# A change to a kernel

A Trainium2 kernel in raw Bass. Each change is traced through the code before it is run; then its result is given, and at the end why.

## The inputs

From the reference program:

~~~python
kernel_name = 'mk_audio_tower_d1_tok_audfeat256_r4_a49ae5'
~~~

The reference program's inputs, by name, type and shape:

~~~text
x: float32 [32, 4, 250]
L0_tok_W1: float32 [64, 4]
L0_tok_b1: float32 [64]
L0_tok_W2: float32 [64, 64]
L0_tok_b2: float32 [64]
L0_tok_W3: float32 [64, 4]
L0_tok_b3: float32 [64]
L0_tok_W4: float32 [64, 64]
L0_tok_b4: float32 [64]
L0_attn_e: float32 [4, 512, 64]
L0_attn_p: float32 [512, 64]
L0_attn_ln_scale: float32 [64]
L0_attn_W_q: float32 [8, 64, 64]
L0_attn_W_k: float32 [8, 64, 64]
L0_attn_W_v: float32 [8, 64, 64]
L0_attn_W_o: float32 [64, 512]
L0_attn_gamma: float32 [1, 8, 1, 1]
L0_ffn_gate_w: float32 [64, 16]
L0_ffn_gate_b: float32 [16]
L0_ffn_w1: float32 [16, 64, 128]
L0_ffn_b1: float32 [16, 128]
L0_ffn_w2: float32 [16, 128, 64]
L0_ffn_b2: float32 [16, 64]
L0_ffn_gamma: float32 [64]
L0_ffn_beta: float32 [64]
~~~

## The kernel

This version passes the check below. Parts that the changes do not touch are left out, as marked.

~~~python
from contextlib import ExitStack
import numpy as np
import concourse.bass as bass
from concourse import mybir
ALU = mybir.AluOpType
ACT = mybir.ActivationFunctionType
AX = mybir.AxisListType
F32 = mybir.dt.float32
F32R = mybir.dt.float32r
BF16 = mybir.dt.bfloat16
ds = bass.ds
B, D_IN, L = 32, 4, 250
D = 64
H = 8
E = 16
F = 128
G = 16
R = 128 // E
STEPS = 8
T = L // 2
PAIRS = B // 2
C = 2 * L
CH = 4
NCHUNK = PAIRS * CH
LANES = 4
ROUNDS = 2
LP = PAIRS // (ROUNDS * LANES)
EPS = 1e-5
BIG = 3.0e38
PARTS = 3
XROWS = PARTS * PARTS * D_IN
AROWS = XROWS + PARTS
HALF = 64
XK = HALF + AROWS
ONES2 = 1.0019378662109375
Q_ROW, ONE_ROW, K_ROW, S_ROWS = 64, 80, 96, 112
GW_LO = 32
W_ROWS = 96
C_IDENT, C_SEL = 0, 128
C_W1, C_W2, C_MS1, C_MS2, C_MG = 256, 257, 258, 259, 260
C_IND = 261
C_COLS = C_IND + H
def constants():
    c = np.zeros((128, C_COLS), np.float32)
    c[:, C_IDENT:C_IDENT + 128] = np.eye(128)
    for half in (0, HALF):
        for part in range(1, PARTS):
            rows = slice(half + part * PARTS * D_IN, half + (part + 1) * PARTS * D_IN)
            for r in (rows, half + XROWS + part):
                c[r, C_W1] = -1.0
                c[r, C_W2] = -1.0 if part == 2 else 0.0
    c[64:, C_MS1] = -1.0
    c[Q_ROW + H:Q_ROW + 2 * H, C_MS2] = -1.0
# ... lines 54 to 63 left out
def build(nc, cst, xin, xparts, aw1, aw2, cw1, cw2, w24, wqT, wkT, wvT, woT, wq, wk, gam, lns,
          gw, gb, w1, b1, w2, b2, fg, fb, out):
    with ExitStack() as ctx:
        def sb(name, shape, dt=F32):
            return ctx.enter_context(nc.sbuf_tensor(name, shape, dt))
        def sem(name):
            return ctx.enter_context(nc.semaphore(name))
        def f32(ap):
            return ap.bitcast(F32)
        bank = [ctx.enter_context(nc.psum_tensor(f"bank{i}", [128, 512], F32)) for i in range(8)]
# ... lines 74 to 91 left out
        g2 = sb("g2", [128, H])
        gneg = sb("gneg", [128, H])
        cap_lo, cap_hi = sb("cap_lo", [128, H]), sb("cap_hi", [128, H])
        spare, spare2 = sb("spare", [T, 1]), sb("spare2", [T, 1])
        mhalf, eps = sb("mhalf", [T, CH]), sb("eps", [T, CH])
        h_all = sb("h_all", [T, NCHUNK, D])
        stats, aggr = sb("stats", [T, CH, 6]), sb("aggr", [T, CH, 2])
        inv = sb("inv", [T, 8, CH])
        hc, z, z2 = sb("hc", [T, CH, D]), sb("z", [T, CH, D]), sb("z2", [T, CH, D])
        xn = sb("xn", [T, CH, 2, D])
        rnd1, rnd2 = sb("rnd1", [128, C], F32R), sb("rnd2", [128, C], F32R)
        s1 = [sb(f"s1_{j}", [128, C], F32R) for j in range(2)]
        m2 = [sb(f"m2_{j}", [S_ROWS, H, C], F32R) for j in range(2)]
        qk = sb("qk", [T, CH, 2, H])
        qkw = sb("qkw", [T, CH, S_ROWS])
        lg = sb("lg", [T, 8, CH, E])
        top = sb("top", [T, 12, CH])
        desc = sb("desc", [T, E])
        wtok = sb("wtok", [T, CH, W_ROWS])
        def phase(*tensors):
            with ExitStack() as scope:
                return [[scope.enter_context(nc.sbuf_tensor(f"{name}{j}", shape, dt)) for j in range(n)]
                        for name, n, shape, dt in tensors]
        st_a, st_b, sh0, sh1, miu, (xa,), (xw,), (x_in,), (x_res,), (x_part,), (wqv_sb,), (wko_sb,), (wraw,), (w1raw,), \
            (awt,), (awr,) = phase(
            ("st_a", LANES, [128, 2, L + 1], F32), ("st_b", LANES, [128, 2, L + 1], F32),
            ("sh0_", LANES, [128, 2, L], F32), ("sh1_", LANES, [128, 2, L], F32), ("miu", LANES, [128, C], F32),
            ("xa", 1, [128, PAIRS * C], BF16), ("xw", 1, [128, PAIRS // 2 * C], BF16),
            ("x_in", 1, [128, 2, L], F32), ("x_res", 1, [128, 2, L], F32), ("x_part", 1, [128, 2, PARTS, L], BF16),
            ("wqv_sb", 1, [128, H, 128], F32), ("wko_sb", 1, [128, H, 64], F32),
            ("wraw", 1, [128, 4, H * D], F32), ("w1raw", 1, [128, G, 128], F32),
            ("awt", 1, [XK, 3, 2, D], F32), ("awr", 1, [XK, 2, 2, D], BF16))
        hn_all = sb("hn_all", [T, NCHUNK, D])
        lgt = sb("lgt", [W_ROWS, C])
        wt = [sb(f"wt{j}", [4 * E, C], F32R) for j in range(2)]
        m1, s2, u_sb, sq, sq2, prob, y_att = phase(
            ("m1_", 2, [128, H, C], F32R), ("s2_", 2, [S_ROWS, C], F32R), ("u", 2, [T, CH, H * D], F32), ("sq", 2, [T, H, D], F32),
            ("sq2_", 2, [T, H, D // 2], F32),
            ("prob", 4, [T, 2, L], F32), ("y_att", 2, [128, L], F32))
        relu_sb, gated, (y_moe,), (yt,), (yt2,), (stats2,), (aggr2,), (inv2,), (yz,), (res,), wb = phase(
            ("relu", 4, [128, C], F32), ("gated", 8, [128, C], F32), ("y_moe", 1, [128, C], F32),
            ("yt", 1, [T, CH, D], F32), ("yt2_", 1, [T, CH, D], F32), ("stats2_", 1, [T, CH, 6], F32), ("aggr2_", 1, [T, CH, 2], F32),
            ("inv2_", 1, [T, 4, CH], F32), ("yz", 1, [T, 4, CH, D], F32), ("res", 1, [T, CH, D], F32),
            ("wb", 2, [128, C], F32))
        ld_w, ld_a, ld_b = sem("ld_w"), sem("ld_a"), sem("ld_b")
        s_prep = sem("s_prep")
        s_prepg = sem("s_prepg")
        s_wprod = sem("s_wprod")
        a_xin, a_split, a_scr = sem("a_xin"), sem("a_split"), sem("a_scr")
        a_xa = [sem(f"a_xa{i}") for i in range(ROUNDS)]
        a_xw = [sem(f"a_xw{i}") for i in range(ROUNDS)]
        a_mm, a_sa, a_sb, a_c, a_miu, a_t, a_h = (
            [sem(f"{n}{j}") for j in range(LANES)] for n in ("a_mm", "a_sa", "a_sb", "a_c", "a_miu", "a_t", "a_h"))
        b_ln, b_inv, b_hc, b_z, b_xn, b_sum = (sem(n) for n in ("b_ln", "b_inv", "b_hc", "b_z", "b_xn", "b_sum"))
        b_xt, b_rnd, b_s1 = sem("b_xt"), sem("b_rnd"), sem("b_s1")
        b_pj, b_ev, b_red, b_gl = (sem(n) for n in ("b_pj", "b_ev", "b_red", "b_gl"))
        b_dup = [sem(f"b_dup{u}") for u in range(4)]
        b_qkw, b_qt, b_rnd2, b_s2, b_row = (sem(n) for n in ("b_qkw", "b_qt", "b_rnd2", "b_s2", "b_row"))
        b_sc, b_exp, b_cap, b_pv = sem("b_sc"), sem("b_exp"), sem("b_cap"), sem("b_pv")
        b_y, b_f, b_half, b_res = sem("b_y"), sem("b_f"), sem("b_half"), sem("b_res")
        c_ln, c_inv, c_hc, c_hn, c_xn = (sem(n) for n in ("c_ln", "c_inv", "c_hc", "c_hn", "c_xn"))
        c_xt, c_rnd, c_s1, c_lgt, c_lgs, c_lg = (sem(n) for n in ("c_xt", "c_rnd", "c_s1", "c_lgt", "c_lgs", "c_lg"))
        c_lsum, c_gate, c_e, c_wtt, c_rndw, c_wt = (sem(n) for n in ("c_lsum", "c_gate", "c_e", "c_wtt", "c_rndw", "c_wt"))
        c_up, c_wb, c_wbs, c_relu, c_gated, c_gatep, c_dn = (
            sem(n) for n in ("c_up", "c_wb", "c_wbs", "c_relu", "c_gated", "c_gatep", "c_dn"))
        c_y, c_f, c_half, c_fin, c_pinv, c_gres, c_pout, c_out = (
            sem(n) for n in ("c_y", "c_f", "c_half", "c_fin", "c_pinv", "c_gres", "c_pout", "c_out"))
        def full(t):
            return t[tuple(slice(None) for _ in t.shape)]
        def wait(eng, s, value):
            if not (isinstance(value, int) and value <= 0):
                eng.wait_ge(s, value)
        W_LOADS = [(wqv_sb[0:64, :, :], wqT), (wko_sb[0:64, :, :], wkT),
                   (wqv_sb[64:128, :, :], wvT), (wko_sb[64:128, :, :], woT)]
        A_LOADS = [(c_sb, cst), (aw1_sb, aw1), (aw2_sb, aw2), (cw1_sb, cw1), (cw2_sb, cw2),
                   (w24_sb, w24), (gam_sb, gam)]
        B_LOADS = [(wraw[:, 0, :], wq), (wraw[:, 1, :], wk), (lns_sb, lns), (gwraw, gw), (gb_sb, gb),
                   (w1raw, w1), (b1_sb, b1), (w2_sb, w2), (b2raw, b2), (fg_sb, fg), (fb_sb, fb)]
        BODY_B = (3, PAIRS - 1)
        BODY_C = (3, PAIRS - 1)
        def steps(eng, step, body):
            first, last = body
            for p in range(first):
                step(p, p % 2, p >= 2, p >= 1, True, True)
            with eng.Fori(0, (last - first) // 2) as i:
                for k in range(2):
                    step(i * 2 + (first + k), (first + k) % 2, True, True, True, True)
            for p in range(last, PAIRS + 2):
                step(p, p % 2, p - 2 < PAIRS, p - 1 < PAIRS, p < PAIRS, p + 1 < PAIRS)
        def first_step(p):
            return isinstance(p, int) and p == 0
        def lane_out(j):
            return bank[2 * j + 1][0:T, :].rearrange("p (c a d) -> p a c d", c=CH, a=2)
        def tokens_a(j, i):
            return h_all[:, 2 * LANES * CH * i:2 * LANES * CH * (i + 1), :]\
                .rearrange("p (a k c) d -> p a k c d", a=2, k=LANES)[:, :, j, :, :]
        def is_g(k):
            return k >= 8 and k % 2 == 0
        def units(v):
            return range(0) if v == 0 else range(3 * (v - 1), 3 * v) if v < 3 else range(2 * v, 2 * v + 2)
        def wait_gated(eng, p, g):
            n_pool = sum(k <= g for k in POOL_GROUPS)
            if g in POOL_GROUPS:
                wait(eng, c_gatep, len(POOL_GROUPS) * p + n_pool)
            else:
                wait(eng, c_gated, (G - len(POOL_GROUPS)) * p + g + 1 - n_pool)
        def gate_group(eng, p, g, j, s_done):
            eng.wait_ge(c_relu, 16 * p + g + 1)
            if g in (0, POOL_GROUPS[0]):
                eng.wait_ge(c_wbs, p + 1)
            wait(eng, c_dn, 8 * p + g // 2 - 3)
            eng.tensor_tensor(gated[g % 8][:, :], relu_sb[g % 4][:, :], wb[j][:, :], ALU.mult).then_inc(s_done, 1)
# ... lines 204 to 213 left out
            def replicate(dst, half, rev, p0, n, s, d0):
                cols = slice(p0 * C, (p0 + n) * C)
                src = xparts[rev, :, :].rearrange("p (d c) -> (p d) c", d=D_IN)[:, cols]
                sp.dma_start(dst[half:half + XROWS, d0 * C:(d0 + n) * C],
                             src.unsqueeze(0).to_broadcast([PARTS, PARTS * D_IN, n * C])).then_inc(s, 16)
# ... lines 219 to 226 left out
            def duplicate(p, j, u):
                sp.wait_ge(b_ev, 16 * p + 9 + 2 * u)
                for a in range(2):
                    sp.dma_start(f32(m1[j][64 - 64 * a:128 - 64 * a, 2 * u + a, :]),
                                 f32(m1[j][64 * a:64 * a + 64, 2 * u + a, :])).then_inc(b_dup[u], 16)
            def step_b(p, j, old2, old, new, ln):
                if new:
                    duplicate(p, j, 0)
                    duplicate(p, j, 1)
                    sp.wait_ge(b_s2, p + 1)
                    wait(sp, b_sc, 16 * (p - 1))
                    for k in range(2):
                        sp.dma_start(f32(m2[j][ONE_ROW + k:ONE_ROW + k + 1, :, :]),
                                     f32(s2[j][Q_ROW + k * H:Q_ROW + (k + 1) * H, :])).then_inc(b_row, 16)
                    duplicate(p, j, 2)
                    duplicate(p, j, 3)
# ... lines 243 to 251 left out
            def done(ins):
                count[0] += 1
                ins.then_inc(s_prepg, 1)
                gp.wait_ge(s_prepg, count[0])
# ... lines 256 to 298 left out
            def wide(t):
                return t.unsqueeze(2).to_broadcast([T, CH, D])
            def centred(p, s_out):
                gp.tensor_tensor(hc[:, :, :], h_all[:, ds(p * CH, CH), :], wide(aggr[:, :, 0]), ALU.subtract)\
                    .then_inc(s_out, 1)
# ... lines 304 to 328 left out
            def step_b(p, j, old2, old, new, ln):
                if first_step(p):
                    b_scales(0)
                if new:
                    for k in range(8):
                        q = k % 2
                        gp.wait_ge(b_ev, 16 * p + k + 1)
                        wait(gp, b_red, 8 * p + k - 1)
                        gp.tensor_tensor(sq2[q][:, :, :], sq[q][:, :, 0:D // 2], sq[q][:, :, D // 2:D], ALU.add)\
                            .then_inc(b_sum, 1)
                    gp.wait_ge(b_red, 8 * p + 8)
                    wait(gp, b_qt, p)
                    gp.tensor_tensor(
                        qkw[:, :, Q_ROW:Q_ROW + 2 * H].rearrange("p c (a h) -> p c a h", a=2),
                        qk[:, :, 0, :].unsqueeze(2).to_broadcast([T, CH, 2, H]), gneg4, ALU.mult).then_inc(b_qkw, 1)
                    gp.tensor_tensor(
                        qkw[:, :, K_ROW:K_ROW + 2 * H].rearrange("p c (a h) -> p c a h", a=2),
                        qk[:, :, 1, :].unsqueeze(2).to_broadcast([T, CH, 2, H]), gneg4, ALU.mult).then_inc(b_qkw, 1)
                if ln:
                    b_scales(p + 1)
# ... lines 349 to 382 left out
            def step_c(p, j, old2, old, new, ln):
                if first_step(p):
                    c_scales(0)
                if ln:
                    c_scales(p + 1)
                if old:
                    for g in POOL_GROUPS:
                        gate_group(gp, p - 1, g, 1 - j, c_gatep)
                if old2:
                    c_result(p - 2)
            steps(gp, step_c, BODY_C)
        @block.scalar
        def _(act):
            act.wait_ge(a_xin, 16)
            for dst, src in W_LOADS:
                act.dma_start(full(dst), full(src)).then_inc(ld_w, 16)
            def evac(j, i, k):
                act.wait_ge(a_mm[j], i * STEPS + k + 1)
                ps = bank[2 * j][:, 0:C].rearrange("p (b l) -> p b l", b=2)
                if k < STEPS - 1:
                    act.activation(st_a[j][:, :, 1:L + 1], ps, ACT.Relu).then_inc(a_sa[j], 1)
                else:
                    wait(act, a_c[j], i)
                    act.activation(sh0[j][0:64, :, 1:L], ps[0:64, :, 0:L - 1], ACT.Relu)
                    act.activation(sh1[j][64:128, :, 0:L - 1], ps[64:128, :, L - 2::-1], ACT.Relu)\
                        .then_inc(a_sa[j], 1)
            def body_a(i):
                for k in range(STEPS):
                    for j in range(LANES):
                        evac(j, i, k)
                for j in range(0, LANES, 2):
                    act.wait_ge(a_c[j], i + 1)
                    wait(act, a_t[j], i)
                    act.activation(miu[j][:, :], bank[2 * j][:, 0:C], ACT.Relu).then_inc(a_miu[j], 1)
                for j in range(1, LANES, 2):
                    act.wait_ge(a_t[j], i + 1)
                    act.activation(tokens_a(j, i), lane_out(j), ACT.Copy).then_inc(a_h[j], 1)
            def round_b(p, j):
                act.wait_ge(b_xt, p + 1)
                wait(act, b_s1, p)
                act.activation(rnd1[:, :], bank[0][:, 0:C], ACT.Copy).then_inc(b_rnd, 1)
                if first_step(p):
                    act.wait_ge(s_prepg, PREP_G)
                wait(act, b_sc, 16 * (p - 1))
                act.activation(s2[j][0:64, :], bank[0][0:64, 0:C], ACT.Copy).then_inc(b_rnd, 1)
            act.wait_ge(s_prepg, PREP_GA)
            for i in range(ROUNDS):
                body_a(i)
            round_b(0, 0)
            def evac_y(p, b):
                act.wait_ge(b_pv, 8 * p + 4 * b + 4)
                wait(act, b_f, p)
                act.activation(y_att[b][:, :], bank[1][:, 0:L], ACT.Copy).then_inc(b_y, 1)
            def step_b(p, j, old2, old, new, ln):
                def exps(v, c):
                    n = 2 * v + c
                    act.wait_ge(b_sc, 16 * (p - 1) + n + 1)
                    wait(act, b_pv, 8 * (p - 1) + v - 1)
                    act.activation(prob[n % 4][:, :, :], bank[5 + n % 3][0:T, 0:C].rearrange("p (h l) -> p h l", h=2),
                                   ACT.Exp).then_inc(b_exp, 1)
                def unit(k):
                    src = bank[2 + k % 3]
                    act.wait_ge(b_pj, 16 * p + k + 1)
                    if is_g(k):
                        wait(act, b_sc, 16 * (p - 1))
                        for a in range(2):
                            last = act.activation(m1[j][64 * a:64 * a + 64, k - 8 + a, :],
                                                  src[64 * a:64 * a + 64, 0:C], ACT.Copy)
                        last.then_inc(b_ev, 1)
                    elif k < 8:
                        wait(act, b_sum, 8 * p + k - 1)
                        act.activation(sq[k % 2][:, :, :], src[0:T, :].rearrange("p (h d) -> p h d", h=H), ACT.Square)\
                            .then_inc(b_ev, 1)
                    else:
                        wait(act, b_pv, 8 * (p - 1))
                        act.activation(u_sb[j][:, (k - 8) // 2, :], src[0:T, :], ACT.Copy).then_inc(b_ev, 1)
                for v in range(8):
                    if new and v == 0 and not first_step(p):
                        round_b(p, j)
                    rest = list(units(v)) if new else []
                    for c in range(2):
                        if old:
                            exps(v, c)
                        if rest:
                            unit(rest.pop(0))
                    if v == 0 and old2:
                        evac_y(p - 2, 1)
                    if v == 4 and old:
                        evac_y(p - 1, 0)
                    for k in rest:
                        unit(k)
                    if new and v == 5:
                        act.wait_ge(b_qt, p + 1)
                        wait(act, b_s2, p)
                        act.activation(rnd2[64:S_ROWS, :], bank[0][64:S_ROWS, 0:C], ACT.Copy).then_inc(b_rnd2, 1)
                    if isinstance(p, int) and p == PAIRS:
                        start_c(v)
            def start_c(v):
                if v == 0:
                    round_c(0)
                else:
                    slot_c(0, 0, False, False, True, True, v - 1)
            def step_b_tail(p, j, old2, old, new, ln):
                if isinstance(p, int) and p == PAIRS + 1:
                    evac_y(p - 2, 1)
                else:
                    step_b(p, j, old2, old, new, ln)
            def round_c(p):
                act.wait_ge(c_xt, p + 1)
                wait(act, c_s1, p)
                act.activation(rnd1[:, :], bank[2][:, 0:C], ACT.Copy).then_inc(c_rnd, 1)
            def slot_c(p, j, old2, old, new, ln, v):
                def relu(g):
                    act.wait_ge(c_up, 16 * (p - 1) + g + 1)
                    wait_gated(act, *((p - 1, g - 4) if g >= 4 else (p - 2, g + 12)))
                    act.activation(relu_sb[g % 4][:, :], bank[4 + g % 4][:, 0:C], ACT.Relu,
                                   bias=b1_sb[:, g:g + 1]).then_inc(c_relu, 1)
                if old2 and v == 2:
                    act.wait_ge(c_dn, 8 * (p - 2) + 8)
                    wait(act, c_f, p - 2)
                    act.activation(y_moe[:, :], bank[1][:, 0:C], ACT.Copy).then_inc(c_y, 1)
                if old:
                    relu(2 * v)
                    relu(2 * v + 1)
                if old and v == 0:
                    act.wait_ge(c_wb, p)
                    for g in (POOL_GROUPS[-1], G - 1):
                        wait_gated(act, p - 3, g)
                    act.activation(wb[1 - j][:, :], bank[0][:, 0:C], ACT.Copy).then_inc(c_wbs, 1)
                if new and v == 0:
                    act.wait_ge(c_lgt, p + 1)
                    wait(act, c_lg, p)
                    act.activation(lgt[:, :], bank[2][0:W_ROWS, 0:C], ACT.Copy).then_inc(c_lgs, 1)
                if new and v == 4:
                    act.wait_ge(c_gate, GATE * p + GATE_D)
                    act.activation(top[:, 7, :], top[:, 6, :], ACT.Exp).then_inc(c_e, 1)
                if ln and v == 6:
                    round_c(p + 1)
                if new and v == 7:
                    act.wait_ge(c_wtt, p + 1)
                    wait(act, c_wt, p)
                    act.activation(rnd2[0:4 * E, :], bank[0][0:4 * E, 0:C], ACT.Copy).then_inc(c_rndw, 1)
            def step_c(p, j, old2, old, new, ln):
                if not first_step(p):
                    for v in range(8):
                        slot_c(p, j, old2, old, new, ln, v)
# ... lines 529 to 532 left out
        def _(dve):
            count = [0]
            def done(ins):
                count[0] += 1
                ins.then_inc(s_prep, 1)
                dve.wait_ge(s_prep, count[0])
# ... lines 539 to 558 left out
            def weights():
                dve.tensor_scalar(g2[:, :], gam_sb[:, :], 2.0, None, ALU.mult)
                dve.tensor_scalar(gneg[:, :], gam_sb[:, :], -1.0, None, ALU.mult)
                done(dve.tensor_scalar(cap_lo[:, :], gam_sb[:, :], 0.0, None, ALU.is_lt))
                done(dve.tensor_scalar(cap_hi[:, :], cap_lo[:, :], BIG, 1.0, ALU.mult, ALU.add))
                dve.wait_ge(s_wprod, 1)
                dve.tensor_tensor(wraw[:, 2, :].rearrange("p (h d) -> p h d", h=H),
                                  bank[6][:, :].rearrange("p (h d) -> p h d", h=H),
                                  g2[:, :].unsqueeze(2).to_broadcast([128, H, D]), ALU.mult)
                done(dve.tensor_copy(wraw[:, 3, :], bank[7][:, :]))
                assert count[0] == PREP_W
            def evac(j, i, k):
                dve.wait_ge(a_mm[j], i * STEPS + k + 1)
                ps = bank[2 * j + 1][:, 0:C].rearrange("p (b l) -> p b l", b=2)
                if k < STEPS - 1:
                    dve.tensor_scalar(st_b[j][:, :, 1:L + 1], ps, 0.0, None, ALU.max).then_inc(a_sb[j], 1)
                else:
                    wait(dve, a_c[j], i)
                    dve.tensor_scalar(sh1[j][0:64, :, 1:L], ps[0:64, :, 0:L - 1], 0.0, None, ALU.max)
                    dve.tensor_scalar(sh0[j][64:128, :, 0:L - 1], ps[64:128, :, L - 2::-1], 0.0, None, ALU.max)\
                        .then_inc(a_sb[j], 1)
# ... lines 580 to 593 left out
            def norm(p, s_ln):
                norm_stats(p, s_ln)
                norm_aggr(p, s_ln)
            def norm_stats(p, s_ln):
                for c in range(CH):
                    last = dve.bn_stats(stats[:, c, :], h_all[:, ds(p * CH + c, 1), :])
                last.then_inc(s_ln, 1)
            def norm_aggr(p, s_ln):
                dve.wait_ge(s_ln, 2 * p + 1)
                wait(dve, b_xn if s_ln is b_ln else c_hn, p)
                dve.memset(spare[:, :], 0.0)
                for c in range(CH):
                    last = dve.bn_aggr(aggr[:, c, :], stats[:, c, :])
                last.then_inc(s_ln, 1)
            def stack_b(p, j):
                dve.wait_ge(b_rnd, 2 * p + 2)
                wait(dve, b_sc, 16 * (p - 1))
                dve.scalar_tensor_tensor(s1[j][:, :], f32(rnd1[:, :]), c_sb[:, C_MS1:C_MS1 + 1],
                                         bank[0][:, 0:C], ALU.mult, ALU.add).then_inc(b_s1, 1)
            weights()
            dve.wait_ge(s_prepg, PREP_GA)
            for i in range(ROUNDS):
                body_a(i)
            stack_b(0, 0)
            for j in range(LANES):
                dve.wait_ge(a_h[j], ROUNDS)
            def residual(p, k):
                rows = h_all[:, ds(p * CH, CH), :]
                part = bank[0][0:T, :].rearrange("p (c a d) -> p c a d", c=CH, a=2)[:, :, k, :]
                if k == 0:
                    dve.wait_ge(b_f, p + 1)
                    dve.tensor_tensor(z2[:, :, :], part, rows, ALU.add).then_inc(b_half, 1)
                else:
                    dve.wait_ge(b_half, p + 1)
                    dve.tensor_tensor(rows, part, z2[:, :, :], ALU.add).then_inc(b_res, 1)
            def step_b(p, j, old2, old, new, ln):
                def caps(v, c):
                    n = 2 * v + c
                    dve.wait_ge(b_exp, 16 * (p - 1) + n + 1)
                    for hh in range(2):
                        h = (2 * v + hh) % H
                        part = prob[n % 4][:, hh, :]
                        last = dve.tensor_scalar(part, part, cap_hi[0:T, h:h + 1], cap_lo[0:T, h:h + 1],
                                                 ALU.min, ALU.max)
                    last.then_inc(b_cap, 1)
                def unit(k):
                    if 2 <= k < 10:
                        n = k - 2
                        if n == 0:
                            wait(dve, b_qkw, 2 * p)
                        dve.wait_ge(b_sum, 8 * p + n + 1)
                        dve.tensor_reduce(qk[:, n // 2, n % 2, :], sq2[n % 2][:, :, :], AX.X, ALU.add)\
                            .then_inc(b_red, 1)
                    if is_g(k):
                        dve.wait_ge(b_ev, 16 * p + k + 1)
                        for a in range(2):
                            rows, h = slice(64 * a, 64 * a + 64), k - 8 + a
                            last = dve.tensor_tensor(m2[j][0:64, h, :], bank[2 + k % 3][rows, 0:C],
                                                     f32(m1[j][rows, h, :]), ALU.subtract)
                        last.then_inc(b_gl, 1)
                if isinstance(p, int) and p == PAIRS - 1:
                    wait(dve, b_xn, PAIRS)
                    norm(0, c_ln)
                for v in range(8):
                    if new and v == 0 and not first_step(p):
                        stack_b(p, j)
                    rest = list(units(v)) if new else []
                    for c in range(2):
                        if old:
                            caps(v, c)
                        if old2 and v == 3 and c == 0:
                            residual(p - 2, 1)
                        if rest:
                            unit(rest.pop(0))
                    for k in rest:
                        unit(k)
                    if v == 2 and old2:
                        residual(p - 2, 0)
                    if new and v == 5:
                        dve.wait_ge(b_rnd2, p + 1)
                        dve.scalar_tensor_tensor(s2[j][64:S_ROWS, :], f32(rnd2[64:S_ROWS, :]),
                                                 c_sb[64:S_ROWS, C_MS2:C_MS2 + 1], bank[0][64:S_ROWS, 0:C],
                                                 ALU.mult, ALU.add).then_inc(b_s2, 1)
                    if ln and v == 0:
                        norm_stats(p + 1, b_ln)
                    if ln and v == 1:
                        norm_aggr(p + 1, b_ln)
                    if isinstance(p, int) and p == PAIRS:
                        start_c(v)
            def start_c(v):
                if v == 0:
                    stack_c(0, 0)
                elif v < 7:
                    for g in (2 * v - 2, 2 * v - 1):
                        group_c(0, 0, False, False, True, True, g)
            def step_b_tail(p, j, old2, old, new, ln):
                if isinstance(p, int) and p == PAIRS + 1:
                    pass
                else:
                    step_b(p, j, old2, old, new, ln)
            def gate_step(p, n):
                def done(ins):
                    ins.then_inc(c_gate, 1)
                def wide(t):
                    return t.unsqueeze(2).to_broadcast([T, CH, E])
                dsc = desc[:, :].unsqueeze(1).to_broadcast([T, CH, E])
                if n == LOGITS:
                    dve.wait_ge(c_lg, p + 1)
                elif n == 0:
                    dve.wait_ge(c_lsum, p + 1)
                else:
                    dve.wait_ge(c_gate, GATE * p + (n - 1 if n == GATE_D else n))
                parts = bank[3][0:T, 0:CH * W_ROWS].rearrange("p (c e) -> p c e", c=CH)
                if n == LOGITS:
                    dve.tensor_tensor(lg[:, 7, :, :], parts[:, :, 0:E], gb_sb[:, :].unsqueeze(1).to_broadcast([T, CH, E]),
                                      ALU.add).then_inc(c_lsum, 1)
                if n == 0:
                    done(dve.tensor_tensor(lg[:, 0, :, :], parts[:, :, GW_LO:GW_LO + E], lg[:, 7, :, :], ALU.add))
                k, src = (0, lg[:, 0, :, :]) if n < 7 else (1, lg[:, 3, :, :])
                if n in (1, 7):
                    done(dve.tensor_reduce(top[:, 2 * k, :], src, AX.X, ALU.max))
# ... lines 715 to 764 left out
            def stack_c(p, j):
                dve.wait_ge(c_rnd, p + 1)
                wait(dve, c_up, 16 * (p - 1))
                dve.scalar_tensor_tensor(s1[j][:, :], f32(rnd1[:, :]), c_sb[:, C_MS1:C_MS1 + 1],
                                         bank[2][:, 0:C], ALU.mult, ALU.add).then_inc(c_s1, 1)
            GATE_AT = {2: (LOGITS, 0), 3: (1, 2, 3), 4: (4, 5, 6), 5: (7, 8, 9), 6: (10, 11), 7: (12,), 8: (13, 14),
                       9: (15, 16), 10: (17,)}
            RESULT_AT = {7: 0, 8: 1, 9: 2, 10: 3}
            def group_c(p, j, old2, old, new, ln, g):
# ... lines 774 to 779 left out
                if isinstance(p, int) and p == 1 and g in (3, 4):
                    residual(PAIRS - 1, g - 3)
                at = GATE_AT.get(g, ()) if new else ()
                for n in at[:1]:
                    gate_step(p, n)
# ... lines 785 to 795 left out
            def step_c(p, j, old2, old, new, ln):
                if not first_step(p):
                    for g in range(16):
                        group_c(p, j, old2, old, new, ln, g)
# ... lines 800 to 804 left out
        def _(pe):
# ... lines 806 to 813 left out
            def xterms(j, i, k):
                p0 = (2 * i * LANES + j) * C
                p1, q = p0 + LANES * C, (i * LANES + j) * C
                lo, hi = slice(0, AROWS), slice(HALF, XK)
                a, b = bank[2 * j], bank[2 * j + 1]
                x1 = xw[:, q:q + C] if k % 2 else xa[:, p1:p1 + C]
                pe.matmul(a[0:64, 0:C], acw[lo, 0, :], xa[lo, p0:p0 + C], start=True, stop=k == 0)
                pe.matmul(b[64:128, 0:C], acw[hi, 0, :], xa[hi, p0:p0 + C], start=True, stop=k == 0)
                pe.matmul(a[64:128, 0:C], acw[lo, 0, :], x1[lo, :], start=True, stop=k == 0)
                return pe.matmul(b[0:64, 0:C], acw[hi, 0, :], x1[hi, :], start=True, stop=k == 0)
            def states(j):
                lo, hi = slice(0, 64), slice(64, 128)
                for src, cols in ((st_a[j], lo), (st_b[j], hi)):
                    for rows, dst in ((lo, bank[2 * j]), (hi, bank[2 * j + 1])):
                        last = pe.matmul(dst[cols, 0:C].rearrange("p (b l) -> p b l", b=2), w24_sb[rows, 0, :],
                                         src[rows, :, 0:L], start=False, stop=True)
                return last
            def step_a(j, i, k):
                if k == 0:
# ... lines 833 to 837 left out
                    xterms(j, i, k).then_inc(a_mm[j], 1)
                else:
                    pe.wait_ge(a_sa[j], i * STEPS + k)
                    pe.wait_ge(a_sb[j], i * STEPS + k)
# ... lines 842 to 845 left out
            def outputs(j, i):
                p0 = (2 * i * LANES + j) * C
                dst = bank[2 * j]
                pe.wait_ge(a_sa[j], i * STEPS + STEPS)
                pe.wait_ge(a_sb[j], i * STEPS + STEPS)
                for h, sh in ((0, sh0[j]), (1, sh1[j])):
                    pe.matmul(dst[64 * h:64 * h + 64, 0:C].rearrange("p (b l) -> p b l", b=2), w24_sb[:, 1, :],
                              sh[:, :, :], start=True, stop=False)
                for h in range(2):
                    x = xa[0:XK, p0 + h * LANES * C:p0 + h * LANES * C + C]
                    last = pe.matmul(dst[64 * h:64 * h + 64, 0:C], acw[:, 1, :], x, start=False, stop=True)
                last.then_inc(a_c[j], 1)
            def body_a(i):
                for k in range(STEPS):
                    for j in range(LANES):
                        step_a(j, i, k)
                for j in range(LANES):
                    outputs(j, i)
                for j in range(LANES):
                    pe.wait_ge(a_miu[j], i + 1)
                    for c in range(CH):
                        last = pe.transpose(bank[2 * j + 1][0:T, c * 128:(c + 1) * 128], miu[j][:, c * T:(c + 1) * T],
                                            ident)
                    last.then_inc(a_t[j], 1)
                    if i == ROUNDS - 1 and j == 0:
                        tokens_b(0)
            def tokens_b(p):
                pe.wait_ge(b_xn, p + 1)
                wait(pe, b_s2, p)
                for c in range(CH):
                    last = pe.transpose(bank[0][:, c * T:(c + 1) * T],
                                        xn[:, c, :, :].rearrange("p a d -> p (a d)"), ident[0:T, 0:T])
                last.then_inc(b_xt, 1)
            for i in range(ROUNDS):
                body_a(i)
            def products(p, v, jj, hh):
                b = v // 4
                if hh == 0:
                    pe.wait_ge(b_cap, 16 * p + 2 * v + 2)
                    if v == 0:
                        pe.wait_ge(b_ev, 16 * (p + 1))
                    if v % 4 == 0:
                        wait(pe, b_y, 2 * p + b)
                h = (2 * v + hh) % H
                for c in range(2):
                    last = pe.matmul(bank[1][64 * c:64 * c + 64, 0:L], u_sb[jj][:, 2 * b + c, h * D:(h + 1) * D],
                                     prob[(2 * v + c) % 4][:, hh, :], start=h == 0, stop=h == H - 1)
                if hh == 1:
                    last.then_inc(b_pv, 1)
            def fold_b(p):
                pe.wait_ge(b_y, 2 * p + 2)
                for c in range(CH):
                    last = pe.transpose(bank[0][0:T, c * 128:(c + 1) * 128],
                                        y_att[c // 2][:, (c % 2) * T:(c % 2 + 1) * T], ident)
                last.then_inc(b_f, 1)
            def step_b(p, j, old2, old, new, ln):
                o = 1 - j
                def scores(v, c):
                    b, hp, n = v // 4, v % 4, 2 * v + c
                    wait(pe, b_exp, 16 * (p - 1) + (n - 2 if n > 2 else (0, -2, -1)[n]))
                    if n < 8 and c == 0:
                        pe.wait_ge(b_gl, 4 * (p - 1) + hp + 1)
                        pe.wait_ge(b_dup[hp], 32 * p)
                    cols = slice((2 * b + c) * T, (2 * b + c + 1) * T)
                    ps = bank[5 + n % 3][0:T, 0:C].rearrange("p (h l) -> p h l", h=2)
                    pe.matmul(ps, s1[o][:, cols], m1[o][:, 2 * hp:2 * hp + 2, b * L:(b + 1) * L],
                              start=True, stop=False)
                    pe.matmul(ps, s2[o][:, cols], m2[o][:, 2 * hp:2 * hp + 2, b * L:(b + 1) * L],
                              start=False, stop=True).then_inc(b_sc, 1)
                def unit(k):
                    dst = bank[2 + k % 3]
                    if k < 3:
                        wait(pe, b_ev, 16 * p)
                        wait(pe, b_gl, 4 * p)
                        if first_step(p) and k == 0:
                            for n in range(LANES):
                                pe.wait_ge(a_h[n], ROUNDS)
                    elif is_g(k - 3):
                        pe.wait_ge(b_gl, 4 * p + (k - 11) // 2 + 1)
                    else:
                        pe.wait_ge(b_ev, 16 * p + k - 2)
                    if k == 0:
                        pe.wait_ge(b_s1, p + 1)
                    c, q = (k // 2, k % 2) if k < 8 else ((k - 8) // 2, 2)
                    for hi_lo, first in ((0, True), (1, False)):
                        if not is_g(k):
                            w = (wqku_hi, wqku_lo)[hi_lo]
                            last = pe.matmul(dst[0:T, :], s1[j][:, c * T:(c + 1) * T], w[:, q, :],
                                             start=first, stop=not first)
                        else:
                            w = (wg_hi, wg_lo)[hi_lo]
                            last = pe.matmul(dst[:, 0:C], w[:, (k - 8) * 64:(k - 6) * 64],
                                             s1[j][:, :], start=first, stop=not first)
                    last.then_inc(b_pj, 1)
                for v in range(8):
                    if new and v == 0 and not first_step(p):
                        tokens_b(p)
                    if old and v == 0:
                        pe.wait_ge(b_row, 32 * p)
                    rest = list(units(v)) if new else []
                    for c in range(2):
                        if old:
                            scores(v, c)
                        if rest:
                            unit(rest.pop(0))
                    for k in rest:
                        unit(k)
                    for hh in range(2):
                        if v == 0 and old2:
                            products(p - 2, 7, j, hh)
                        if v > 0 and old:
                            products(p - 1, v - 1, o, hh)
                    if old2 and v == 1:
                        if new:
                            pe.wait_ge(b_s1, p + 1)
                        fold_b(p - 2)
                    if new and v == 5:
                        pe.wait_ge(b_qkw, 2 * p + 2)
                        wait(pe, b_res, p - 1)
                        for c in range(CH):
                            last = pe.transpose(bank[0][0:S_ROWS, c * T:(c + 1) * T], qkw[:, c, :], ident[0:T, 0:T])
                        last.then_inc(b_qt, 1)
                    if isinstance(p, int) and p == PAIRS:
                        start_c(v)
            def start_c(v):
                if v == 0:
                    pe.wait_ge(b_ev, 16 * PAIRS)
                    tokens_c(0)
                else:
                    slot_c(0, 0, False, False, True, True, v - 1)
            def step_b_tail(p, j, old2, old, new, ln):
                if isinstance(p, int) and p == PAIRS + 1:
                    products(p - 2, 7, j, 0)
                    products(p - 2, 7, j, 1)
                else:
                    step_b(p, j, old2, old, new, ln)
            def down(p, v, jj):
                y = bank[1]
                if v == 0:
                    wait(pe, c_y, p)
                    pe.matmul(y[:, 0:C], b2_st[:, :], wt[jj][:, :], start=True, stop=False, skip_group_check=True)
                for g in (2 * v, 2 * v + 1):
                    wait_gated(pe, p, g)
                for k in range(2):
                    g = 2 * v + k
                    last = pe.matmul(y[64 * k:64 * k + 64, 0:C], w2_sb[:, g, :], gated[g % 8][:, :],
                                     start=False, stop=v == 7, skip_group_check=True)
                last.then_inc(c_dn, 1)
            def tokens_c(p):
                pe.wait_ge(c_xn, p + 1)
                wait(pe, c_lgs, p)
                for c in range(CH):
                    last = pe.transpose(bank[2][:, c * T:(c + 1) * T],
                                        xn[:, c, :, :].rearrange("p a d -> p (a d)"), ident[0:T, 0:T])
                last.then_inc(c_xt, 1)
            def slot_c(p, j, old2, old, new, ln, v):
                o = 1 - j
                def up(g):
                    wait(pe, c_relu, 16 * (p - 1) + g - 3)
                    for w, first in ((w1_hi, True), (w1_lo, False)):
                        last = pe.matmul(bank[4 + g % 4][:, 0:C], w[:, g, :], s1[o][:, :], start=first, stop=not first)
                    last.then_inc(c_up, 1)
                if old:
                    up(2 * v)
                    up(2 * v + 1)
                if old and v == 0:
                    pe.wait_ge(c_wt, p)
                    pe.matmul(bank[0][:, 0:C], sel[:, :], wt[o][0:2 * E, :], start=True, stop=True).then_inc(c_wb, 1)
                if isinstance(p, int) and p == 1 and v == 1:
                    pe.wait_ge(c_wbs, 1)
                    fold_b(PAIRS - 1)
                if new and v == 7:
                    pe.wait_ge(c_gate, GATE * (p + 1))
                    wait(pe, c_wbs, p)
                    pe.wait_ge(b_res, PAIRS if not first_step(p) else PAIRS - 1)
                    for c in range(CH):
                        last = pe.transpose(bank[0][0:W_ROWS, c * T:(c + 1) * T], wtok[:, c, :], ident[0:T, 0:T])
                    last.then_inc(c_wtt, 1)
                if v < 2 and old2:
                    down(p - 2, v + 6, j)
                if v >= 2 and old:
                    down(p - 1, v - 2, o)
                if new and v == 0:
                    pe.wait_ge(c_s1, p + 1)
                    pe.matmul(bank[2][0:W_ROWS, 0:C], gw_st[:, :], s1[j][:, :], start=True, stop=True).then_inc(c_lgt, 1)
                if new and v == 1:
                    pe.wait_ge(c_lgs, p + 1)
                    wait(pe, c_fin, 3 * (p - 3) + 1)
                    for c in range(CH):
                        last = pe.transpose(bank[3][0:T, c * W_ROWS:(c + 1) * W_ROWS], lgt[:, c * T:(c + 1) * T],
                                            ident[0:W_ROWS, 0:W_ROWS])
                    last.then_inc(c_lg, 1)
                if old2 and v == 3:
                    pe.wait_ge(c_y, p - 1)
                    if new:
                        pe.wait_ge(c_gate, GATE * p + 1)
                    for c in range(CH):
                        last = pe.transpose(bank[3][0:T, c * 128:(c + 1) * 128], y_moe[:, c * T:(c + 1) * T], ident)
                    last.then_inc(c_f, 1)
                if ln and v == 6:
                    tokens_c(p + 1)
            def step_c(p, j, old2, old, new, ln):
                if not first_step(p):
                    for v in range(8):
                        slot_c(p, j, old2, old, new, ln, v)
            pe.wait_ge(s_prepg, PREP_G)
            steps(pe, step_b_tail, BODY_B)
            slot_c(0, 0, False, False, True, True, 7)
            steps(pe, step_c, BODY_C)
SPLIT = 4
PREP_A = 5
PREP_W = 8
PREP_GX = 2
PREP_GA = PREP_GX + 6 * LANES
PREP_G = PREP_GA + 26
GATE_D = 9
POOL_GROUPS = (6, 8)
LOGITS = -1
GATE = 18
def kernel(**inputs):
    import concourse.bacc as bacc
    from concourse.bass_utils import run_bass_kernel_spmd
    def a(name):
        return np.asarray(inputs[name])
    def rows(x, n):
        return np.broadcast_to(x[None], (n,) + x.shape)
    def stacked(w, bias, halves):
        o = np.zeros((XK, D), np.float32)
        for r in range(halves):
            if w is not None:
                o[r * HALF:r * HALF + XROWS] = np.tile(w.T, (PARTS * PARTS, 1))
            o[r * HALF + XROWS:r * HALF + AROWS] = bias
        return o
    x = a("x").transpose(1, 0, 2).reshape(D_IN * B, L)
    W2T, W4T = a("L0_tok_W2").T, a("L0_tok_W4").T
    w_q, w_k, w_v = a("L0_attn_W_q"), a("L0_attn_W_k"), a("L0_attn_W_v")
    qT, kT, vT = (w.transpose(2, 0, 1) for w in (w_q, w_k, w_v))
    oT = a("L0_attn_W_o").reshape(D, H, D).transpose(2, 1, 0)
    b2 = np.zeros((4 * E, 128), np.float32)
    b2[:, 0:D] = np.tile(a("L0_ffn_b2"), (4, 1))
    gate_w = np.zeros((128, W_ROWS), np.float32)
    gate_w[:, 0:E] = gate_w[:, GW_LO:GW_LO + E] = np.tile(a("L0_ffn_gate_w"), (2, 1))
    w1 = a("L0_ffn_w1").reshape(E, D, G, R)
    arrays = {
        "cst": constants(),
        "xin": np.stack([x, x[:, ::-1]], axis=1),
        "aw1": stacked(a("L0_tok_W1"), a("L0_tok_b1"), 2),
        "aw2": stacked(None, a("L0_tok_b2"), 2),
        "cw1": stacked(a("L0_tok_W3"), a("L0_tok_b3"), 1),
        "cw2": stacked(None, a("L0_tok_b4"), 1),
        "w24": np.stack([np.tile(W2T, (2, 1)), np.tile(W4T, (2, 1))], axis=1),
        "wqT": np.concatenate([qT, qT], axis=2),
        "wkT": kT,
        "wvT": np.concatenate([vT, vT], axis=2),
        "woT": oT,
        "wq": np.tile(w_q.transpose(1, 0, 2).reshape(D, H * D), (2, 1)),
        "wk": np.tile(w_k.transpose(1, 0, 2).reshape(D, H * D), (2, 1)),
# ... lines 1103 to 1106 left out
        "w1": np.tile(w1.transpose(1, 2, 0, 3).reshape(D, G, 128), (2, 1, 1)),
# ... lines 1108 to 1115 left out
    for name, v in arrays.items():
        v = np.ascontiguousarray(v)
        ins[f"in_{name}"] = v
        args[name] = nc.dram_tensor(f"in_{name}", v.shape, mybir.dt.from_np(v.dtype), kind="ExternalInput").ap()
    out = nc.dram_tensor("out", (B, L, D), F32, kind="ExternalOutput").ap()
    xparts = nc.dram_tensor("xparts", (2, PARTS, D_IN * B * L), BF16, kind="Internal").ap()
# ... lines 1122 to 1125 left out
~~~

## The check

Each version is built for the chip and then run in the instruction-level simulator with its race detector on. The run must end, and the outputs must be finite and agree with the reference within bounds. A version can fail by a data race, a semaphore race, a deadlock, NaN or inf, wrong values, a read of memory that it has not written, or a refusal by the build. The simulator fills memory that was never written with NaN and refuses most reads of bytes that still belong to an earlier tile. The race detector takes semaphore waits and drains, with what follows from them, as order. Queue order serves between TensorE's matmuls and transposes, except in the row-tile case below; on another engine it does not order a compute instruction's write after an earlier compute instruction's read, whatever the distance. It also counts as data races, when nothing orders them, two engines on one PSUM bank and 32-partition quadrant, reads included; two matmuls from different row tiles of one tiling mode into one bank and quadrant; and two Pool instructions in which different Q7 cores both read or both write the same 16 partitions, the cores being counted from each operand's start partition. A wait on an engine's compute instruction covers its earlier compute instructions. Most reads of SBUF or PSUM bytes last written under another tensor's name are refused, padding included.

## Change 1, to the kernel above

~~~diff
--- before.py
+++ after.py
@@ -127,7 +127,7 @@
         m1, s2, u_sb, sq, sq2, prob, y_att = phase(
             ("m1_", 2, [128, H, C], F32R), ("s2_", 2, [S_ROWS, C], F32R), ("u", 2, [T, CH, H * D], F32), ("sq", 2, [T, H, D], F32),
             ("sq2_", 2, [T, H, D // 2], F32),
-            ("prob", 4, [T, 2, L], F32), ("y_att", 2, [128, L], F32))
+            ("prob", PROBS, [T, 2, L], F32), ("y_att", 2, [128, L], F32))
         relu_sb, gated, (y_moe,), (yt,), (yt2,), (stats2,), (aggr2,), (inv2,), (yz,), (res,), wb = phase(
             ("relu", 4, [128, C], F32), ("gated", 8, [128, C], F32), ("y_moe", 1, [128, C], F32),
             ("yt", 1, [T, CH, D], F32), ("yt2_", 1, [T, CH, D], F32), ("stats2_", 1, [T, CH, 6], F32), ("aggr2_", 1, [T, CH, 2], F32),
@@ -432,13 +432,13 @@
             def evac_y(p, b):
                 act.wait_ge(b_pv, 8 * p + 4 * b + 4)
                 wait(act, b_f, p)
-                act.activation(y_att[b][:, :], bank[1][:, 0:L], ACT.Copy).then_inc(b_y, 1)
+                act.activation(y_att[b][:, :], bank[1][:, b * 256:b * 256 + L], ACT.Copy).then_inc(b_y, 1)
             def step_b(p, j, old2, old, new, ln):
                 def exps(v, c):
                     n = 2 * v + c
                     act.wait_ge(b_sc, 16 * (p - 1) + n + 1)
-                    wait(act, b_pv, 8 * (p - 1) + v - 1)
-                    act.activation(prob[n % 4][:, :, :], bank[5 + n % 3][0:T, 0:C].rearrange("p (h l) -> p h l", h=2),
+                    wait(act, b_pv, 8 * (p - 1) + v - 3)
+                    act.activation(prob[n % PROBS][:, :, :], bank[5 + n % 3][0:T, 0:C].rearrange("p (h l) -> p h l", h=2),
                                    ACT.Exp).then_inc(b_exp, 1)
                 def unit(k):
                     src = bank[2 + k % 3]
@@ -465,9 +465,9 @@
                             exps(v, c)
                         if rest:
                             unit(rest.pop(0))
-                    if v == 0 and old2:
+                    if v == 1 and old2:
                         evac_y(p - 2, 1)
-                    if v == 4 and old:
+                    if v == 5 and old:
                         evac_y(p - 1, 0)
                     for k in rest:
                         unit(k)
@@ -632,7 +632,7 @@
                     dve.wait_ge(b_exp, 16 * (p - 1) + n + 1)
                     for hh in range(2):
                         h = (2 * v + hh) % H
-                        part = prob[n % 4][:, hh, :]
+                        part = prob[n % PROBS][:, hh, :]
                         last = dve.tensor_scalar(part, part, cap_hi[0:T, h:h + 1], cap_lo[0:T, h:h + 1],
                                                  ALU.min, ALU.max)
                     last.then_inc(b_cap, 1)
@@ -661,13 +661,13 @@
                     for c in range(2):
                         if old:
                             caps(v, c)
-                        if old2 and v == 3 and c == 0:
+                        if old2 and v == 4 and c == 0:
                             residual(p - 2, 1)
                         if rest:
                             unit(rest.pop(0))
                     for k in rest:
                         unit(k)
-                    if v == 2 and old2:
+                    if v == 3 and old2:
                         residual(p - 2, 0)
                     if new and v == 5:
                         dve.wait_ge(b_rnd2, p + 1)
@@ -885,11 +885,11 @@
                     if v == 0:
                         pe.wait_ge(b_ev, 16 * (p + 1))
                     if v % 4 == 0:
-                        wait(pe, b_y, 2 * p + b)
+                        wait(pe, b_y, 2 * (p - 1) + b + 1)
                 h = (2 * v + hh) % H
                 for c in range(2):
-                    last = pe.matmul(bank[1][64 * c:64 * c + 64, 0:L], u_sb[jj][:, 2 * b + c, h * D:(h + 1) * D],
-                                     prob[(2 * v + c) % 4][:, hh, :], start=h == 0, stop=h == H - 1)
+                    last = pe.matmul(bank[1][64 * c:64 * c + 64, b * 256:b * 256 + L], u_sb[jj][:, 2 * b + c, h * D:(h + 1) * D],
+                                     prob[(2 * v + c) % PROBS][:, hh, :], start=h == 0, stop=h == H - 1)
                 if hh == 1:
                     last.then_inc(b_pv, 1)
             def fold_b(p):
@@ -950,12 +950,13 @@
                             unit(rest.pop(0))
                     for k in rest:
                         unit(k)
-                    for hh in range(2):
-                        if v == 0 and old2:
-                            products(p - 2, 7, j, hh)
-                        if v > 0 and old:
-                            products(p - 1, v - 1, o, hh)
-                    if old2 and v == 1:
+                    for n in (v - 2, v - 1) if v % 2 else ():
+                        for hh in range(2):
+                            if n < 0 and old2:
+                                products(p - 2, 7, j, hh)
+                            if n >= 0 and old:
+                                products(p - 1, n, o, hh)
+                    if old2 and v == 2:
                         if new:
                             pe.wait_ge(b_s1, p + 1)
                         fold_b(p - 2)
@@ -1059,6 +1060,7 @@
 PREP_GA = PREP_GX + 6 * LANES
 PREP_G = PREP_GA + 26
 GATE_D = 9
+PROBS = 8
 POOL_GROUPS = (6, 8)
 LOGITS = -1
 GATE = 18
~~~

### Trace

1. Hunks in order.
- `prob` grows from 4 to `PROBS` = 8 tiles of [T, 2, L] fp32 in the phase-B scope.
- ACT `evac_y` reads `bank[1][:, b*256:b*256+L]`.
- ACT `exps`: the `b_pv` threshold goes from `v - 1` to `v - 3`; slot `n % 8`.
- ACT `evac_y(p-2, 1)` moves to v=1, `evac_y(p-1, 0)` to v=5.
- DVE `caps`: slot `n % 8`.
- DVE `residual(p-2, 1)` moves to v=4, `residual(p-2, 0)` to v=3.
- PE `products`: the `b_y` threshold goes from `2p + b` to `2(p-1) + b + 1`; output columns `b*256`; slot `% 8`.
- PE schedule: products run in pairs at odd v; `fold_b` moves to v=2.
- New constant `PROBS = 8`.

2. Space. Each `prob` tile is 2·250·4 = 2000 B, so growth is 8000 B per partition. Phase B holds m1 32000, s2 4000, u 16384, sq 4096, sq2 2048, prob 16000, y_att 2000 = 76528 B. Phase A has xa, xw, wraw and w1raw alone at 16000+8000+8192+8192 B, but `hn_all` (16384), `lgt` and `wt` are allocated only after it. Lines 74 to 91 are left out, so the total cannot be formed. Columns 256..505 fit in the 512 of `bank[1]`.

3. New PE schedule in step p with `old`. v=1 gives n = −1, 0: `products(p-2, 7)` if old2, then `products(p-1, 0)`. v=3 gives products 1, 2; v=5 gives 3, 4; v=7 gives 5, 6. Product 7 runs at v=1 of the next step, or in `step_b_tail`. Each product is still issued once and in order, so `b_pv` still counts 8 per pair: product v of pair q makes `b_pv` = 8q+v+1.

4. `prob` reuse. `exps(v, c)` overwrites slot `n % 8`, last read by product v−4, whose completion is 8(p−1)+v−3. The wait equals that. For v=0, step 2: threshold 5, product 4 of pair 0, which read slots 0 and 1. That product waited on `b_cap`, which also orders the DVE caps. The first write of slots 4..7 is at step 1, v=2, behind `b_sc`, far after phase A. The reuse is covered exactly.

5. Who touches `bank[1]` around the half change? `products(q, 3)` ends group b=0 in columns 0..249. `products(q, 4)` starts group b=1 with `start=h == 0` (h = 8 % 8 = 0) in columns 256..505, on partitions 0..63 and 64..127, so all four quadrants. `evac_y(q, 0)` reads `bank[1][:, 0:250]`, all partitions, after `act.wait_ge(b_pv, 8*p + 4*b + 4)`, that is 8q+4.
The old wait in product 4 was `b_y >= 2q+1`, which is the increment of `evac_y(q, 0)`: it kept the bank to one engine at a time. The new value for b=1 is 2(q−1)+2 = 2q, met by `evac_y(q-1, 1)`. Does anything else hold product 4 behind `evac_y(q, 0)`?

6. First trip: step p=1, q=0, v=5. PE issues `scores(5,0)`, unit 10, `scores(5,1)`, unit 11, `products(0,3)`, `products(0,4)`. Product 3 raises `b_pv` to 4. Product 4 waits `b_cap >= 10` and `wait(pe, b_y, 0)`, which emits nothing. `b_cap` = 10 comes from `caps(4,1)`, behind `exps(4,1)`, which sits at v=4 on ACT, before `evac_y(0,0)` at v=5. So the four matmuls of product 4 are not behind the copy.
The other direction: `evac_y(0,0)` waits `b_pv >= 4` and `wait(act, b_f, 0)` (nothing). The ACT work before it is `exps(5,0)` (`b_sc >= 11`, `b_pv >= 2`), unit 10 (`b_pj >= 27`), `exps(5,1)` (`b_sc >= 12`). All these increments come from PE instructions issued before product 3. `b_pv` = 5 comes only with the end of product 4, and ACT does not wait for it. So the copy is not behind product 4 either.
ACT reads and PE writes `bank[1]` on the same quadrants with no order in either direction. The Trainium skill, "PSUM — Partial Sum Buffer", states that two engines on one bank and quadrant collide even at disjoint columns, and that guards must go by bank × quadrant, not address. The check counts it as a data race. Both are released by the end of product 3, so they also overlap in time.

7. The other boundary, step p=2, v=1: `products(0,7)` raises `b_pv` to 8, then `products(1,0)` waits `b_y >= 1` (was 2), `b_cap >= 18`, `b_ev >= 32`. `evac_y(0,1)` raises `b_y` to 2 and sits on ACT after `exps(1,1)`; `b_cap` = 18 follows `exps(0,1)` of step 2, and `b_ev` = 32 is from step 1. The same unordered pair appears, columns 256.. read against columns 0.. written. In a middle trip, q=7, product 4 waits `b_y >= 14` while `evac_y(7,0)` gives 15: again one short. At the end, `evac_y(15,1)` has no following product.

8. Values in `bank[1]`. The `start` of group b=1 clears the bank's written-bits, not data; group b=0 is complete by then in PE order, and its columns are rewritten with `start` in the next pair. Same-column reuse is ordered: `products(q,0)` waits 2q−1, which is `evac_y(q-1,0)`. No wrong sum arises here.

9. Does a hang come before step 1, v=5? Step 0 has no `old` work, and its units are unchanged. In step 1, `exps` thresholds on `b_pv` are ≤ 0 up to v=3, 1 at v=4 (product 0, PE v=1), 2 at v=5 (product 1, PE v=3). Product 0 needs `b_cap >= 2` (DVE v=0), product 2 needs 6 (DVE v=2), product 3 needs 8. PE's `scores(5,1)` waits `b_exp >= 9`, from `exps(4,0)`. Each producer lies earlier than its consumer, so the run reaches the point of step 6.

10. Later places. `fold_b(p-2)` at PE v=2 waits `b_y >= 2(p-2)+2`, given by ACT at v=1 after product 7 at PE v=1; `scores(2,·)` before it need `b_exp` from `exps(0,1)` and `exps(1,0)`, both earlier on ACT. `residual(p-2,0)` at DVE v=3 waits `b_f`, given at PE v=2; `residual(p-2,1)` at v=4 gives `b_res`, awaited by PE at v=5 before `bank[0]` is rewritten. No cycle forms. ACT's `u_sb[j]` write in unit 9 at step 2 waits `b_pv >= 8`, covering `products(0,7)`. At p=16 `start_c` interleaves with these, and parts of `group_c` and `gate_step` are left out; this lies after the finding.

11. Weighing. The slot widening and the moved residual and fold are consistent. The relaxed `b_y` wait treats two column halves of `bank[1]` as separate buffers, which leaves `evac_y(0,0)` and `products(0,4)` unordered on one bank and all quadrants, on every schedule, from step 1. A refusal for SBUF space would come earlier but cannot be established from 8000 B of growth. The forecast is a data race by PSUM bank conflict.

Verdict before the run: it fails with a data race (chance of passing: 3 in 100).

### Result

The version failed with a data race.

~~~text
PsumBankConflict: PSUM bank conflict (core 0): Activation READ(bank1) and the earlier PE WRITE(bank1) both use PSUM bank 1, partitions 0-31, and nothing orders them: the earlier instruction is PE instruction #671 and engine Activation is only synchronized with PE instructions through #668.
Prior Instruction I-5551 :  PE Matmult out=[dt.float32@bank1_set+256:[[512, 64], [1, 250]]] in=[dt.float32@prob0_set+250:[[500, 125], [1, 250]], dt.float32@u0_set+1088:[[2048, 125], [1, 64]]] start_tensor_calc=False stop_tensor_calc=False tile_size=(128, 64) tile_position=(0, 0) 
Current Instruction I-1381 : ACT Activation wait:S[b_pv]>=4 out=[dt.float32@y_att0_set:[[250, 128], [1, 250]]] in=[dt.float32@bank1_set:[[512, 128], [1, 250]], 0, 1, 0] func=ActivationFunctionType.Copy  update:S[b_y]++1
~~~

## Trying a fix

Steps 5 and 6 of the trace found it. ACT's copy with `b_pv` >= 4 is `evac_y(0, 0)`; PE #671, reading `prob0` +250 and `u0` +1088 and writing `bank1` +256, belongs to `products(0, 4)` with hh=1, while that wait covers PE only through #668. Product 4 needs `b_y` >= 2p+1, product 0 needs 2p.

~~~diff
--- before.py
+++ after.py
@@ -886,5 +886,5 @@
                         pe.wait_ge(b_ev, 16 * (p + 1))
                     if v % 4 == 0:
-                        wait(pe, b_y, 2 * (p - 1) + b + 1)
+                        wait(pe, b_y, 2 * p + b)
                 h = (2 * v + hh) % H
                 for c in range(2):
~~~

The count 2p+b puts product 4 behind `evac_y(p, 0)` and product 0 behind `evac_y(p-1, 1)`, so both boundaries of `bank[1]` are ordered; the halves, eight `prob` slots and paired products stay. The new risk is a cycle: at v=5 and v=1 the copy needs only PE work issued before the waiting product, so none forms. What remains is a fault hidden in the overlay of the larger `prob` or in left-out lines, which seems unlikely. Chance of passing: 88 in 100.

The patched version passed the check.

The run confirms that the restored count orders the message's pair, and that the paired products with eight `prob` slots build and end without a deadlock; the patched version was not run on a chip. The patch cures the fault and adds no order beyond it. It gives up the overlap of the copy with the next group's matmuls, so the column halves, though kept, no longer free a wait. The same line serves both boundaries; the code shows no other place to mend.

## Why change 1 failed

The rule that decides the case comes from the Trainium skill, "PSUM — Partial Sum Buffer": two engines on one bank and 32-partition quadrant collide even at disjoint columns, so a guard goes by bank and quadrant, not by address. Before the change the wait in `products` counted the copy's own increment and so kept the engines apart.

On a chip, where the two accesses overlap, that page reports `PSUM_COLLISION`, status 1004, and mostly wrong data for colliding readers.

The trace in hindsight. The forecast was right. Steps 5 and 6 decided it. A slip in step 4: "The first write of slots 4..7 is at step 1, v=2"; n = 2v + c puts slots 4 and 5 at v=2 and slots 6 and 7 at v=3, without effect on the outcome. Step 6 has two more: its list of ACT work before `evac_y(0,0)` leaves out unit 11 (`b_pj >= 28`), which the second pass of the loop over c runs and whose increment PE also gives before product 3; and "Both are released by the end of product 3, so they also overlap in time" passes over product 4's own wait `b_cap >= 10`, so the overlap in time was not shown. The missing order alone makes the race. The space doubt of steps 2 and 11 rested on left-out allocations; the result settles it, since the version built with `PROBS = 8`. The second race of step 7 was not reached in the failing run, and the patched line orders it as well. Step 10's tail rested on left-out lines; the patched version ran through it and passed.

To carry over. When a change splits one PSUM bank into column halves and loosens a wait as if they were two buffers, check that each matmul group is still ordered, by a wait or a chain of waits, against the other engine's access to the other half. Disjoint columns of one bank and quadrant give no separation.
